# Merging of the combined-map copy into one instruction, coarser map signalling, and a split of the last pair's "away" rows over both accumulators and two engines

A Trainium2 kernel in raw Bass, reviewed for correctness before it was run.

## The reference

~~~python
import numpy as np
import jax
import jax.numpy as jnp
def _softmax(x, axis=-1):
    return jax.nn.softmax(x, axis=axis)
def _gelu(x):
    return jax.nn.gelu(x, approximate=True)
def _silu(x):
    return jax.nn.silu(x)
def _sigmoid(x):
    return jax.nn.sigmoid(x)
def _layernorm(x, axis=-1, eps=1e-05):
    m = jnp.mean(x, axis=axis, keepdims=True)
    v = jnp.var(x, axis=axis, keepdims=True)
    return (x - m) / jnp.sqrt(v + eps)
def _scatter_add(tgt, idx, src, axis=0):
    return tgt.at[idx].add(src)
def _segment_sum(src, seg, n):
    return jax.ops.segment_sum(src, seg, n)
kernel_name = 'mk_cond_resid_d2_seqx_r2_2fd003'
def setup_inputs(seed: int=0):
    np.random.seed(seed)
    _w = jnp.asarray
    def _rec_inputs():
        import jax
        import jax.numpy as jnp
        _rk = jax.random.key(seed)
        x = -7.109e-05 + 0.9999 * jax.random.normal(jax.random.fold_in(_rk, 1), (128, 128, 2048), jnp.float32)
        _lenS = 128 - jax.random.randint(jax.random.fold_in(_rk, 7), (128,), 0, max(1, 128 // 4) + 1, jnp.int32)
        _lenS2 = 128 - jax.random.randint(jax.random.fold_in(_rk, 8), (128,), 0, max(1, 128 // 4) + 1, jnp.int32)
        itok_B_0_15 = jax.random.randint(jax.random.fold_in(_rk, 11), (128,), 0, 16, jnp.int32)
        itok_B_0_31 = jax.random.randint(jax.random.fold_in(_rk, 12), (128,), 0, 32, jnp.int32)
        return (x, itok_B_0_15, itok_B_0_31)
    x, itok_B_0_15, itok_B_0_31 = _rec_inputs()
    def _L0_cond_setup():
        import jax, jax.numpy as jnp
        import numpy as np
        NUM_CONDITIONS = 16
        IN_CH = 128
        OUT_CH = 128
        B = 64
        T = 2048
        key = jax.random.key(seed)
        k_x, k_w, k_c = jax.random.split(key, 3)
        x = jax.random.normal(k_x, (B, IN_CH, T), dtype=jnp.float32)
        bound = float(np.sqrt(6.0 / IN_CH))
        weights = jax.random.uniform(k_w, (NUM_CONDITIONS, IN_CH, OUT_CH), dtype=jnp.float32, minval=-bound, maxval=bound)
        condition = jax.random.randint(k_c, (B,), 0, NUM_CONDITIONS, dtype=jnp.int64)
        return {'x': x, 'weights': weights, 'condition': condition}
    _L0_cond_all = _L0_cond_setup()
    _L0_cond_in = {k: v for k, v in _L0_cond_all.items() if k in ('weights',)}
    del _L0_cond_all
    def _L1_cond_setup():
        import jax, jax.numpy as jnp
        import numpy as np
        S, C, D = (32, 128, 128)
        B, T = (64, 2048)
        key = jax.random.key(seed)
        k_x, k_w, k_s = jax.random.split(key, 3)
        x = jax.random.normal(k_x, (B, C, T), dtype=jnp.float32)
        subjects = jax.random.randint(k_s, (B,), 0, S, dtype=jnp.int64)
        std = float(np.sqrt(2.0 / (C + D)))
        weights = jax.random.normal(k_w, (S, C, D), dtype=jnp.float32) * std * (1.0 / np.sqrt(C))
        biases = jnp.zeros((S, 1, D), dtype=jnp.float32)
        return {'x': x, 'subjects': subjects, 'weights': weights, 'biases': biases}
    _L1_cond_all = _L1_cond_setup()
    _L1_cond_in = {k: v for k, v in _L1_cond_all.items() if k in ('weights', 'biases')}
    del _L1_cond_all
    return {'x': x, 'itok_B_0_15': itok_B_0_15, 'itok_B_0_31': itok_B_0_31, 'L0_cond_weights': _L0_cond_in['weights'], 'L1_cond_weights': _L1_cond_in['weights'], 'L1_cond_biases': _L1_cond_in['biases']}
def reference(x, itok_B_0_15, itok_B_0_31, L0_cond_weights, L1_cond_weights, L1_cond_biases):
    import jax
    import jax.numpy as jnp
    def _L0_cond_ref(x, weights, condition):
        import jax, jax.numpy as jnp
        import numpy as np
        NUM_CONDITIONS = 16
        IN_CH = 128
        OUT_CH = 128
        B = 64
        T = 2048
        W = weights[condition]
        return jnp.einsum('bct,bcd->bdt', x, W)
    def _L1_cond_ref(x, subjects, weights, biases):
        import jax, jax.numpy as jnp
        import numpy as np
        S, C, D = (32, 128, 128)
        B, T = (64, 2048)
        w = weights[subjects]
        b = biases[subjects]
        out = jnp.einsum('bct,bcd->bdt', x, w)
        return out + jnp.transpose(b, (0, 2, 1))
    x = x + _L0_cond_ref(x, L0_cond_weights, itok_B_0_15)
    x = x + _L1_cond_ref(x, itok_B_0_31, L1_cond_weights, L1_cond_biases)
    return x
_drawn_inputs = setup_inputs
def setup_inputs(seed=0):
    import zlib
    import numpy as np
    out = dict(_drawn_inputs(seed))
    spreads = {'L1_cond_biases': (0.0, 0.1)}
    factors = {}
    for name, (base, spread) in spreads.items():
        noise = np.random.default_rng([zlib.crc32(name.encode()), seed]).standard_normal(out[name].shape)
        drawn = base * np.exp(spread * noise) if base else spread * noise
        out[name] = jnp.asarray(drawn.astype(out[name].dtype))
    for name, factor in factors.items():
        out[name] = (out[name] * factor).astype(out[name].dtype)
    return out
~~~

## The kernel before

This version passed the check below.

~~~python
import concourse.bass as bass
from concourse import mybir
from contextlib import ExitStack
def conditioned_residual_kernel(
    nc: bass.Bass,
    x: bass.AP,
    conds: bass.AP,
    w0T: bass.AP,
    w1: bass.AP,
    bias1: bass.AP,
    out: bass.AP,
):
    fp32 = mybir.dt.float32
    int32 = mybir.dt.int32
    ALU = mybir.AluOpType
    ACT = mybir.ActivationFunctionType
    POOL = mybir.EngineType.Pool
    B, C, T = x.shape
    S0, S1 = w0T.shape[1], w1.shape[1]
    HC = C // 2
    CHUNK = 512
    HALF = T // 2
    SLOTS = 8
    PAIRS = B // 2
    TURNS = PAIRS // SLOTS
    LOAD = 16
    x_pairs = x.rearrange("(q k) (i u) t -> q (k i) (u t)", k=2, u=2)
    out_pairs = out.rearrange("(q k) (i u) t -> q (k i) (u t)", k=2, u=2)
    AWAY = 4
    last_rows = out_pairs[PAIRS - 1, :, :].rearrange("(k r h e) f -> k h e r f", k=2, r=4, h=2)
    away_rows = out[B - 2, :, :].rearrange("(m e u) t -> e m u t", e=8, u=2)[AWAY, :, :, :]
    ctx = ExitStack()
    with ctx:
        def sb(name, shape, dt=fp32):
            return ctx.enter_context(nc.sbuf_tensor(name, shape, dt))
        def pb(name, shape):
            return ctx.enter_context(nc.psum_tensor(name, shape, fp32))
        def sem(name):
            return ctx.enter_context(nc.semaphore(name))
        cond_sb = sb("cond_sb", [1, 2, B], int32)
        cond_rep = sb("cond_rep", [S1, B], int32)
        row = sb("row", [S1, B], int32)
        onehot = sb("onehot", [S1, B])
        w0T_sb = sb("w0T_sb", [C, S0, C])
        w1_sb = sb("w1_sb", [C, S1, C])
        bias_sb = sb("bias_sb", [C, S1])
        biasT = sb("biasT", [S1, 2, HC])
        bias_of = sb("bias_of", [C, B])
        biasT_last = sb("biasT_last", [S1, C])
        biasT_away = sb("biasT_away", [S1, 16])
        bias_last = sb("bias_last", [C, 2])
        bias_away = sb("bias_away", [16, 2])
        last = sb("last", [C, 2 * T])
        spare = sb("spare", [C, T])
        aside = sb("aside", [5, 2, 32], int32)
        ident = sb("ident", [C, C])
        map0T = sb("map0T", [C, 2, 2, 2, HC])
        map1 = sb("map1", [C, 2, 2, 2, HC])
        both = sb("both", [C, 2, 2, C])
        both_away = sb("both_away", [HC, 2, 16])
        xt = sb("xt", [C, SLOTS, 2 * T])
        acc0 = pb("acc0", [C, T])
        acc1 = pb("acc1", [C, T])
        CB = T - CHUNK
        cond_loaded = sem("cond_loaded")
        rep_loaded = sem("rep_loaded")
        w0_loaded = sem("w0_loaded")
        w1_loaded = sem("w1_loaded")
        bias_loaded = sem("bias_loaded")
        zeroed = sem("zeroed")
        ident_ready = sem("ident_ready")
        row_ready = sem("row_ready")
        onehot_ready = sem("onehot_ready")
        turned = sem("turned")
        biasT_ready = sem("biasT_ready")
        picked = sem("picked")
        bias_ready = sem("bias_ready")
        maps_ready = [sem(f"maps_ready{s}") for s in range(SLOTS)]
        combined = sem("combined")
        both_ready = [sem(f"both_ready{s}") for s in range(SLOTS)]
        lo_done0 = sem("lo_done0")
        lo_done1 = sem("lo_done1")
        hi_done0 = sem("hi_done0")
        hi_done1 = sem("hi_done1")
        lo_out = [sem(f"lo_out{s}") for s in range(SLOTS)]
        hi_out = [sem(f"hi_out{s}") for s in range(SLOTS)]
        x_loaded = [sem(f"x_loaded{q}") for q in range(SLOTS)]
        stored = [sem(f"stored{q}") for q in range(SLOTS)]
        picked_last = sem("picked_last")
        picked_away = sem("picked_away")
        bias_last_ready = sem("bias_last_ready")
        bias_away_ready = sem("bias_away_ready")
        away_done = sem("away_done")
        away_out = sem("away_out")
        low_stored = [sem(f"low_stored{h}") for h in range(2)]
        mid_stored = [sem(f"mid_stored{h}") for h in range(2)]
        high_stored = [sem(f"high_stored{h}") for h in range(2)]
        aside_filled = [sem(f"aside_filled{h}") for h in range(2)]
        away_stored = [sem(f"away_stored{a}") for a in range(2)]
        w0T_v = w0T_sb[:, :, :].rearrange("p s (i u) -> p s u i", u=2)
        w1_v = w1_sb[:, :, :].rearrange("p s (i u) -> p s u i", u=2)
        ident_v = ident[:, :].rearrange("p (i u) -> p u i", u=2)
        block = ctx.enter_context(nc.Block())
        @block.sync
        def _(sp):
            sp.dma_start(w0T_sb[:, :, :], w0T).then_inc(w0_loaded, LOAD)
            sp.dma_start(w1_sb[:, :, :], w1).then_inc(w1_loaded, LOAD)
            for q in range(PAIRS):
                slot = q % SLOTS
                if q >= SLOTS:
                    sp.wait_ge(stored[slot], LOAD * (q // SLOTS))
                sp.dma_start(xt[:, slot, :], x_pairs[q, :, :]).then_inc(x_loaded[slot], LOAD)
        @block.gpsimd
        def _(pool):
            nc.gpsimd.memset(ident[:, :], 0.0).then_inc(zeroed, 1)
            nc.gpsimd.iota(row[:, :], [[0, B]], base=0, channel_multiplier=1).then_inc(row_ready, 1)
            pool.wait_ge(zeroed, 1)
            nc.gpsimd.affine_select(out=ident[:, :], in_=ident[:, :], compare_op=ALU.not_equal, fill=1.0, base=0,
                                    pattern=[[-1, C]], channel_multiplier=1).then_inc(ident_ready, 1)
            pool.wait_ge(ident_ready, 1)
            pool.wait_ge(cond_loaded, LOAD)
            pool.wait_ge(w0_loaded, LOAD)
            pool.wait_ge(w1_loaded, LOAD)
            GROUP = 16
            for b in range(B):
                if b % GROUP == 0:
                    _, i0 = nc.values_load_multi_w_load_instructions(
                        cond_sb[0:1, 0, b:b + GROUP], engines=[POOL], min_val=0, max_val=S0 - 1,
                        skip_runtime_bounds_check_because="conditions index the maps")
                    _, i1 = nc.values_load_multi_w_load_instructions(
                        cond_sb[0:1, 1, b:b + GROUP], engines=[POOL], min_val=0, max_val=S1 - 1,
                        skip_runtime_bounds_check_because="conditions index the maps")
                q, k = b // 2, b % 2
                if q >= 2 and k == 0:
                    pool.wait_ge(combined, q - 1)
                nc.gpsimd.tensor_tensor(map0T[:, q % 2, :, k, :], w0T_v[:, bass.ds(i0[b % GROUP], 1), :, :], ident_v, ALU.add)
                nc.gpsimd.tensor_tensor(map1[:, q % 2, k, :, :], w1_v[:, bass.ds(i1[b % GROUP], 1), :, :], ident_v,
                                        ALU.add).then_inc(maps_ready[q % SLOTS], 1)
            for h in range(2):
                nc.gpsimd.dma_start(aside[:, :, h * 16:(h + 1) * 16],
                                    row[0:5, 0:64].rearrange("p (a b) -> p a b", a=2)[:, :, 0:16]).then_inc(aside_filled[h], LOAD)
                if h == 0:
                    pool.wait_ge(hi_out[SLOTS - 1], 2 * TURNS)
                at = 32 * h
                nc.gpsimd.dma_start(last_rows[0, h, AWAY + 1:8, :, :],
                                    last[at + 4 * AWAY + 4:at + 32, :]).then_inc(mid_stored[h], LOAD)
                nc.gpsimd.dma_start(last_rows[1, h, :, :, :],
                                    last[HC + at:HC + at + 32, :]).then_inc(high_stored[h], LOAD)
        @block.tensor
        def _(pe):
            pe.wait_ge(bias_loaded, LOAD)
            pe.wait_ge(ident_ready, 1)
            nc.tensor.matmul(acc0[0:S1, 0:C], bias_sb[:, :], ident[:, :], start=True, stop=True).then_inc(turned, 1)
            pe.wait_ge(onehot_ready, 1)
            pe.wait_ge(biasT_ready, 1)
            nc.tensor.matmul(acc1[:, 0:B], biasT[:, :, :], onehot[:, :], start=True, stop=True).then_inc(picked, 1)
            nc.tensor.matmul(acc0[:, CHUNK:CHUNK + 2], biasT_last[:, :], onehot[:, B - 2:B], start=True, stop=True).then_inc(picked_last, 1)
            nc.tensor.matmul(acc1[0:16, CHUNK:CHUNK + 2], biasT_away[:, :], onehot[:, B - 2:B], start=True, stop=True).then_inc(picked_away, 1)
            def combine(slot, ready):
                pe.wait_ge(maps_ready[slot], ready)
                for u in range(2):
                    last = nc.tensor.matmul(acc1[:, CB + u * 2 * C:CB + (u + 1) * 2 * C],
                                            map0T[:, slot % 2, u, :, :], map1[:, slot % 2, :, :, :], start=True, stop=True)
                last.then_inc(combined, 1)
            def term(acc, k, u, buf, slot, j):
                return nc.tensor.matmul(acc[:, j * CHUNK:(j + 1) * CHUNK], both[k * HC:(k + 1) * HC, buf, u, :],
                                        xt[k * HC:(k + 1) * HC, slot, u * T + j * CHUNK:u * T + (j + 1) * CHUNK],
                                        start=u == 0, stop=u == 1)
            def pair(slot, outs, outs_before, next_maps, next_both, loads, begins, ends):
                buf = slot % 2
                prev, next = (slot - 1) % SLOTS, (slot + 1) % SLOTS
                if begins:
                    pe.wait_ge(both_ready[0], 1)
                pe.wait_ge(x_loaded[slot], loads)
                term(acc0, 0, 0, buf, slot, 0)
                term(acc1, 1, 0, buf, slot, 0)
                term(acc0, 0, 1, buf, slot, 0)
                term(acc1, 1, 1, buf, slot, 0)
                term(acc0, 0, 0, buf, slot, 1)
                term(acc1, 1, 0, buf, slot, 1)
                term(acc0, 0, 1, buf, slot, 1).then_inc(lo_done0, 1)
                term(acc1, 1, 1, buf, slot, 1).then_inc(lo_done1, 1)
                if not begins:
                    pe.wait_ge(hi_out[prev], outs_before)
                if not ends:
                    combine(next, next_maps)
                term(acc0, 0, 0, buf, slot, 2)
                term(acc1, 1, 0, buf, slot, 2)
                term(acc0, 0, 1, buf, slot, 2)
                term(acc1, 1, 1, buf, slot, 2)
                term(acc0, 0, 0, buf, slot, 3)
                if not ends:
                    pe.wait_ge(both_ready[next], next_both)
                term(acc1, 1, 0, buf, slot, 3)
                term(acc0, 0, 1, buf, slot, 3).then_inc(hi_done0, 1)
                if not ends:
                    pe.wait_ge(lo_out[slot], outs)
                term(acc1, 1, 1, buf, slot, 3).then_inc(hi_done1, 1)
            def group(twos, twos_before, twos_after, after, now, loads, begins, ends):
                for s in range(SLOTS):
                    wraps = s == SLOTS - 1
                    pair(s, twos, twos_before if s == 0 else twos, twos_after if wraps else twos,
                         after if wraps else now, loads, begins and s == 0, ends and wraps)
            pe.wait_ge(bias_ready, 1)
            pe.wait_ge(bias_last_ready, 1)
            pe.wait_ge(bias_away_ready, 1)
            combine(0, 2)
            group(2, 0, 4, 2, 1, LOAD, True, False)
            with pe.Fori(2, TURNS) as now:
                group(now * 2, now * 2 - 2, now * 2 + 2, now + 1, now, now * LOAD, False, False)
            group(2 * TURNS, 2 * TURNS - 2, 2 * TURNS + 2, TURNS + 1, TURNS, TURNS * LOAD, False, True)
            pe.wait_ge(lo_out[SLOTS - 1], 2 * TURNS)
            pe.wait_ge(hi_out[SLOTS - 1], 2 * TURNS)
            for j in range(T // CHUNK):
                for u in range(2):
                    away = nc.tensor.matmul(acc0[0:16, j * CHUNK:(j + 1) * CHUNK], both_away[:, u, :],
                                            xt[0:HC, SLOTS - 1, u * T + j * CHUNK:u * T + (j + 1) * CHUNK],
                                            start=u == 0, stop=u == 1)
            away.then_inc(away_done, 1)
        @block.vector
        def _(dve):
            dve.wait_ge(row_ready, 1)
            dve.wait_ge(rep_loaded, LOAD)
            nc.vector.tensor_tensor(onehot[:, :], cond_rep[:, :], row[:, :], ALU.is_equal).then_inc(onehot_ready, 1)
            dve.wait_ge(turned, 1)
            nc.vector.tensor_copy(biasT[:, :, :], acc0[0:S1, 0:C].rearrange("s (i u) -> s u i", u=2))
            nc.vector.tensor_copy(biasT_last[:, :].rearrange("c (u s r) -> c u r s", u=2, r=4),
                                  acc0[0:S1, 0:C].rearrange("c (r s u) -> c u r s", u=2, r=4))
            nc.vector.tensor_copy(biasT_away[:, :].rearrange("c (m u) -> c m u", u=2),
                                  acc0[0:S1, 0:C].rearrange("c (m e u) -> c e m u", e=8, u=2)[:, AWAY, :, :]).then_inc(biasT_ready, 1)
            dve.wait_ge(picked, 1)
            nc.vector.tensor_copy(bias_of[:, :], acc1[:, 0:B]).then_inc(bias_ready, 1)
            dve.wait_ge(picked_last, 1)
            nc.vector.tensor_copy(bias_last[:, :], acc0[:, CHUNK:CHUNK + 2]).then_inc(bias_last_ready, 1)
            dve.wait_ge(picked_away, 1)
            nc.vector.tensor_copy(bias_away[:, :], acc1[0:16, CHUNK:CHUNK + 2]).then_inc(bias_away_ready, 1)
            dve.wait_ge(bias_ready, 1)
            def even_out(to, bias, a):
                nc.vector.tensor_scalar(to[0:HC, a:a + HALF], acc0[0:HC, a:a + HALF], bias[0:HC, :], None, ALU.add)
                return nc.vector.tensor_scalar(to[0:HC, T + a:T + a + HALF], acc0[HC:C, a:a + HALF], bias[HC:C, :], None, ALU.add)
            for q in range(PAIRS):
                to, bias = xt[:, q % SLOTS, :], bias_of[:, 2 * q:2 * q + 1]
                if q == PAIRS - 1:
                    dve.wait_ge(bias_last_ready, 1)
                    to, bias = last[:, :], bias_last[:, 0:1]
                dve.wait_ge(lo_done0, q + 1)
                even_out(to, bias, 0).then_inc(lo_out[q % SLOTS], 1)
                dve.wait_ge(hi_done0, q + 1)
                even_out(to, bias, HALF).then_inc(hi_out[q % SLOTS], 1)
            dve.wait_ge(bias_away_ready, 1)
            dve.wait_ge(away_done, 1)
            nc.vector.tensor_scalar(spare[0:16, 0:HALF], acc0[0:16, 0:HALF], bias_away[:, 0:1], None, ALU.add)
            nc.vector.tensor_scalar(spare[HC:HC + 16, HALF:T], acc0[0:16, HALF:T], bias_away[:, 0:1], None,
                                    ALU.add).then_inc(away_out, 1)
        @block.scalar
        def _(act):
            act.dma_start(cond_sb[:, :, :], conds).then_inc(cond_loaded, LOAD)
            act.dma_start(bias_sb[:, :], bias1).then_inc(bias_loaded, LOAD)
            act.dma_start(cond_rep[:, :], conds[0:1, 1, :].to_broadcast([S1, B])).then_inc(rep_loaded, LOAD)
            act.wait_ge(bias_ready, 1)
            def copy_maps(q):
                act.wait_ge(combined, q + 1)
                crossed = acc1[:, CB:T].rearrange("p (u k c) -> p u k c", u=2, k=2)
                if q == PAIRS - 1:
                    for k in range(2):
                        for u in range(2):
                            nc.scalar.activation(
                                both[k * HC:(k + 1) * HC, 1, u, :].rearrange("p (v s r) -> p v r s", v=2, r=4),
                                crossed[k * HC:(k + 1) * HC, u, k, :].rearrange("p (v r s) -> p v r s", v=2, r=4), ACT.Identity)
                    for u in range(2):
                        copied = nc.scalar.activation(
                            both_away[:, u, :].rearrange("p (m v) -> p v m", v=2),
                            crossed[0:HC, u, 0, :].rearrange("p (v m e) -> p e v m", v=2, e=8)[:, AWAY, :, :], ACT.Identity)
                    copied.then_inc(both_ready[q % SLOTS], 1)
                    return
                nc.scalar.activation(both[0:HC, q % 2, :, :], crossed[0:HC, :, 0, :], ACT.Identity)
                nc.scalar.activation(both[HC:C, q % 2, :, :], crossed[HC:C, :, 1, :], ACT.Identity).then_inc(both_ready[q % SLOTS], 1)
            def odd_out(to, bias, v, a):
                return nc.scalar.activation(to[HC:C, v * T + a:v * T + a + HALF], acc1[v * HC:(v + 1) * HC, a:a + HALF],
                                            ACT.Identity, bias=bias[v * HC:(v + 1) * HC, :])
            copy_maps(0)
            for q in range(PAIRS):
                to, bias = xt[:, q % SLOTS, :], bias_of[:, 2 * q + 1:2 * q + 2]
                if q == PAIRS - 1:
                    act.wait_ge(bias_last_ready, 1)
                    to, bias = last[:, :], bias_last[:, 1:2]
                act.wait_ge(lo_done1, q + 1)
                odd_out(to, bias, 0, 0)
                if q < PAIRS - 1:
                    copy_maps(q + 1)
                odd_out(to, bias, 1, 0).then_inc(lo_out[q % SLOTS], 1)
                act.wait_ge(hi_done1, q + 1)
                odd_out(to, bias, 0, HALF)
                odd_out(to, bias, 1, HALF).then_inc(hi_out[q % SLOTS], 1)
                act.wait_ge(hi_out[q % SLOTS], 2 * (q // SLOTS + 1))
                if q < PAIRS - 1:
                    act.dma_start(out_pairs[q, :, :], to).then_inc(stored[q % SLOTS], LOAD)
            for h in range(2):
                act.dma_start(last_rows[0, h, 0:AWAY, :, :], last[32 * h:32 * h + 4 * AWAY, :]).then_inc(low_stored[h], LOAD)
            act.wait_ge(away_out, 1)
            for a in range(2):
                act.dma_start(away_rows[:, :, a * HALF:(a + 1) * HALF],
                              spare[a * HC:a * HC + 16, a * HALF:(a + 1) * HALF]).then_inc(away_stored[a], LOAD)
            for q in range(SLOTS):
                act.wait_ge(stored[q], LOAD * (TURNS if q < SLOTS - 1 else TURNS - 1))
            for h in range(2):
                act.wait_ge(low_stored[h], LOAD)
                act.wait_ge(aside_filled[h], LOAD)
                act.wait_ge(mid_stored[h], LOAD)
                act.wait_ge(high_stored[h], LOAD)
                act.wait_ge(away_stored[h], LOAD)
def kernel(x, itok_B_0_15, itok_B_0_31, L0_cond_weights, L1_cond_weights, L1_cond_biases):
    import numpy as _np
    import concourse.bacc as _bacc
    from concourse import mybir as _mybir
    from concourse.bass_utils import run_bass_kernel_spmd as _run
    laid_out = {
        "x": _np.asarray(x),
        "conds": _np.stack([_np.asarray(itok_B_0_15), _np.asarray(itok_B_0_31)])[None],
        "w0T": _np.asarray(L0_cond_weights).transpose(2, 0, 1),
        "w1": _np.asarray(L1_cond_weights).transpose(1, 0, 2),
        "bias1": _np.asarray(L1_cond_biases)[:, 0, :].transpose(1, 0),
    }
    nc = _bacc.Bacc("TRN2", target_bir_lowering=False, num_devices=1)
    arrays, args = {}, []
    for name, a in laid_out.items():
        a = _np.ascontiguousarray(a)
        arrays[f"in_{name}_dram"] = a
        args.append(nc.dram_tensor(f"in_{name}_dram", a.shape, _mybir.dt.from_np(a.dtype), kind="ExternalInput").ap())
    x = arrays["in_x_dram"]
    args.append(nc.dram_tensor("out_0_dram", x.shape, _mybir.dt.from_np(x.dtype), kind="ExternalOutput").ap())
    conditioned_residual_kernel(nc, *args)
    r = _run(nc, [arrays], core_ids=[0])
    return r.results[0]["out_0_dram"]
~~~

## The change

The change shortens the steady loop and the tail. One ScalarE activation now copies the whole combined bank into a `both` widened by a k axis, and `maps_ready` counts once per pair, with its wait placed earlier in TensorE's stream. In the tail, the sixteen "away" rows are computed in the low halves of `acc0` and `acc1` instead of across all of `acc0`. VectorE and ScalarE each drain one half under their own semaphores, so the final stores can start sooner.

~~~diff
--- before.py
+++ after.py
@@ -55,9 +55,9 @@
         aside = sb("aside", [5, 2, 32], int32)
         ident = sb("ident", [C, C])
         map0T = sb("map0T", [C, 2, 2, 2, HC])
         map1 = sb("map1", [C, 2, 2, 2, HC])
-        both = sb("both", [C, 2, 2, C])
+        both = sb("both", [C, 2, 2, 2, C])
         both_away = sb("both_away", [HC, 2, 16])
         xt = sb("xt", [C, SLOTS, 2 * T])
         acc0 = pb("acc0", [C, T])
         acc1 = pb("acc1", [C, T])
@@ -89,10 +89,10 @@
         picked_last = sem("picked_last")
         picked_away = sem("picked_away")
         bias_last_ready = sem("bias_last_ready")
         bias_away_ready = sem("bias_away_ready")
-        away_done = sem("away_done")
-        away_out = sem("away_out")
+        away_done = [sem(f"away_done{a}") for a in range(2)]
+        away_out = [sem(f"away_out{a}") for a in range(2)]
         low_stored = [sem(f"low_stored{h}") for h in range(2)]
         mid_stored = [sem(f"mid_stored{h}") for h in range(2)]
         high_stored = [sem(f"high_stored{h}") for h in range(2)]
         aside_filled = [sem(f"aside_filled{h}") for h in range(2)]
@@ -133,10 +133,11 @@
                 q, k = b // 2, b % 2
                 if q >= 2 and k == 0:
                     pool.wait_ge(combined, q - 1)
                 nc.gpsimd.tensor_tensor(map0T[:, q % 2, :, k, :], w0T_v[:, bass.ds(i0[b % GROUP], 1), :, :], ident_v, ALU.add)
-                nc.gpsimd.tensor_tensor(map1[:, q % 2, k, :, :], w1_v[:, bass.ds(i1[b % GROUP], 1), :, :], ident_v,
-                                        ALU.add).then_inc(maps_ready[q % SLOTS], 1)
+                added = nc.gpsimd.tensor_tensor(map1[:, q % 2, k, :, :], w1_v[:, bass.ds(i1[b % GROUP], 1), :, :], ident_v, ALU.add)
+                if k == 1:
+                    added.then_inc(maps_ready[q % SLOTS], 1)
             for h in range(2):
                 nc.gpsimd.dma_start(aside[:, :, h * 16:(h + 1) * 16],
                                     row[0:5, 0:64].rearrange("p (a b) -> p a b", a=2)[:, :, 0:16]).then_inc(aside_filled[h], LOAD)
                 if h == 0:
@@ -155,19 +156,18 @@
             pe.wait_ge(biasT_ready, 1)
             nc.tensor.matmul(acc1[:, 0:B], biasT[:, :, :], onehot[:, :], start=True, stop=True).then_inc(picked, 1)
             nc.tensor.matmul(acc0[:, CHUNK:CHUNK + 2], biasT_last[:, :], onehot[:, B - 2:B], start=True, stop=True).then_inc(picked_last, 1)
             nc.tensor.matmul(acc1[0:16, CHUNK:CHUNK + 2], biasT_away[:, :], onehot[:, B - 2:B], start=True, stop=True).then_inc(picked_away, 1)
-            def combine(slot, ready):
-                pe.wait_ge(maps_ready[slot], ready)
+            def combine(slot):
                 for u in range(2):
                     last = nc.tensor.matmul(acc1[:, CB + u * 2 * C:CB + (u + 1) * 2 * C],
                                             map0T[:, slot % 2, u, :, :], map1[:, slot % 2, :, :, :], start=True, stop=True)
                 last.then_inc(combined, 1)
             def term(acc, k, u, buf, slot, j):
-                return nc.tensor.matmul(acc[:, j * CHUNK:(j + 1) * CHUNK], both[k * HC:(k + 1) * HC, buf, u, :],
+                return nc.tensor.matmul(acc[:, j * CHUNK:(j + 1) * CHUNK], both[k * HC:(k + 1) * HC, buf, u, k, :],
                                         xt[k * HC:(k + 1) * HC, slot, u * T + j * CHUNK:u * T + (j + 1) * CHUNK],
                                         start=u == 0, stop=u == 1)
-            def pair(slot, outs, outs_before, next_maps, next_both, loads, begins, ends):
+            def pair(slot, outs, outs_before, next_count, loads, begins, ends):
                 buf = slot % 2
                 prev, next = (slot - 1) % SLOTS, (slot + 1) % SLOTS
                 if begins:
                     pe.wait_ge(both_ready[0], 1)
@@ -176,48 +176,50 @@
                 term(acc1, 1, 0, buf, slot, 0)
                 term(acc0, 0, 1, buf, slot, 0)
                 term(acc1, 1, 1, buf, slot, 0)
                 term(acc0, 0, 0, buf, slot, 1)
+                if not ends:
+                    pe.wait_ge(maps_ready[next], next_count)
                 term(acc1, 1, 0, buf, slot, 1)
                 term(acc0, 0, 1, buf, slot, 1).then_inc(lo_done0, 1)
                 term(acc1, 1, 1, buf, slot, 1).then_inc(lo_done1, 1)
                 if not begins:
                     pe.wait_ge(hi_out[prev], outs_before)
                 if not ends:
-                    combine(next, next_maps)
+                    combine(next)
                 term(acc0, 0, 0, buf, slot, 2)
                 term(acc1, 1, 0, buf, slot, 2)
                 term(acc0, 0, 1, buf, slot, 2)
                 term(acc1, 1, 1, buf, slot, 2)
                 term(acc0, 0, 0, buf, slot, 3)
                 if not ends:
-                    pe.wait_ge(both_ready[next], next_both)
+                    pe.wait_ge(both_ready[next], next_count)
                 term(acc1, 1, 0, buf, slot, 3)
                 term(acc0, 0, 1, buf, slot, 3).then_inc(hi_done0, 1)
                 if not ends:
                     pe.wait_ge(lo_out[slot], outs)
                 term(acc1, 1, 1, buf, slot, 3).then_inc(hi_done1, 1)
-            def group(twos, twos_before, twos_after, after, now, loads, begins, ends):
+            def group(twos, twos_before, after, now, loads, begins, ends):
                 for s in range(SLOTS):
                     wraps = s == SLOTS - 1
-                    pair(s, twos, twos_before if s == 0 else twos, twos_after if wraps else twos,
-                         after if wraps else now, loads, begins and s == 0, ends and wraps)
+                    pair(s, twos, twos_before if s == 0 else twos, after if wraps else now, loads, begins and s == 0, ends and wraps)
             pe.wait_ge(bias_ready, 1)
             pe.wait_ge(bias_last_ready, 1)
             pe.wait_ge(bias_away_ready, 1)
-            combine(0, 2)
-            group(2, 0, 4, 2, 1, LOAD, True, False)
+            pe.wait_ge(maps_ready[0], 1)
+            combine(0)
+            group(2, 0, 2, 1, LOAD, True, False)
             with pe.Fori(2, TURNS) as now:
-                group(now * 2, now * 2 - 2, now * 2 + 2, now + 1, now, now * LOAD, False, False)
-            group(2 * TURNS, 2 * TURNS - 2, 2 * TURNS + 2, TURNS + 1, TURNS, TURNS * LOAD, False, True)
-            pe.wait_ge(lo_out[SLOTS - 1], 2 * TURNS)
-            pe.wait_ge(hi_out[SLOTS - 1], 2 * TURNS)
+                group(now * 2, now * 2 - 2, now + 1, now, now * LOAD, False, False)
+            group(2 * TURNS, 2 * TURNS - 2, TURNS + 1, TURNS, TURNS * LOAD, False, True)
             for j in range(T // CHUNK):
+                acc, at = (acc0, acc1)[j // 2], j % 2 * CHUNK
                 for u in range(2):
-                    away = nc.tensor.matmul(acc0[0:16, j * CHUNK:(j + 1) * CHUNK], both_away[:, u, :],
+                    away = nc.tensor.matmul(acc[0:16, at:at + CHUNK], both_away[:, u, :],
                                             xt[0:HC, SLOTS - 1, u * T + j * CHUNK:u * T + (j + 1) * CHUNK],
                                             start=u == 0, stop=u == 1)
-            away.then_inc(away_done, 1)
+                if j % 2 == 1:
+                    away.then_inc(away_done[j // 2], 1)
         @block.vector
         def _(dve):
             dve.wait_ge(row_ready, 1)
             dve.wait_ge(rep_loaded, LOAD)
@@ -247,35 +249,32 @@
                 even_out(to, bias, 0).then_inc(lo_out[q % SLOTS], 1)
                 dve.wait_ge(hi_done0, q + 1)
                 even_out(to, bias, HALF).then_inc(hi_out[q % SLOTS], 1)
             dve.wait_ge(bias_away_ready, 1)
-            dve.wait_ge(away_done, 1)
-            nc.vector.tensor_scalar(spare[0:16, 0:HALF], acc0[0:16, 0:HALF], bias_away[:, 0:1], None, ALU.add)
-            nc.vector.tensor_scalar(spare[HC:HC + 16, HALF:T], acc0[0:16, HALF:T], bias_away[:, 0:1], None,
-                                    ALU.add).then_inc(away_out, 1)
+            dve.wait_ge(away_done[0], 1)
+            nc.vector.tensor_scalar(spare[0:16, 0:HALF], acc0[0:16, 0:HALF], bias_away[:, 0:1], None, ALU.add).then_inc(away_out[0], 1)
         @block.scalar
         def _(act):
             act.dma_start(cond_sb[:, :, :], conds).then_inc(cond_loaded, LOAD)
             act.dma_start(bias_sb[:, :], bias1).then_inc(bias_loaded, LOAD)
             act.dma_start(cond_rep[:, :], conds[0:1, 1, :].to_broadcast([S1, B])).then_inc(rep_loaded, LOAD)
             act.wait_ge(bias_ready, 1)
             def copy_maps(q):
                 act.wait_ge(combined, q + 1)
-                crossed = acc1[:, CB:T].rearrange("p (u k c) -> p u k c", u=2, k=2)
                 if q == PAIRS - 1:
+                    crossed = acc1[:, CB:T].rearrange("p (u k c) -> p u k c", u=2, k=2)
                     for k in range(2):
                         for u in range(2):
                             nc.scalar.activation(
-                                both[k * HC:(k + 1) * HC, 1, u, :].rearrange("p (v s r) -> p v r s", v=2, r=4),
+                                both[k * HC:(k + 1) * HC, 1, u, k, :].rearrange("p (v s r) -> p v r s", v=2, r=4),
                                 crossed[k * HC:(k + 1) * HC, u, k, :].rearrange("p (v r s) -> p v r s", v=2, r=4), ACT.Identity)
                     for u in range(2):
                         copied = nc.scalar.activation(
                             both_away[:, u, :].rearrange("p (m v) -> p v m", v=2),
                             crossed[0:HC, u, 0, :].rearrange("p (v m e) -> p e v m", v=2, e=8)[:, AWAY, :, :], ACT.Identity)
                     copied.then_inc(both_ready[q % SLOTS], 1)
                     return
-                nc.scalar.activation(both[0:HC, q % 2, :, :], crossed[0:HC, :, 0, :], ACT.Identity)
-                nc.scalar.activation(both[HC:C, q % 2, :, :], crossed[HC:C, :, 1, :], ACT.Identity).then_inc(both_ready[q % SLOTS], 1)
+                nc.scalar.activation(both[:, q % 2, :, :, :], acc1[:, CB:T], ACT.Identity).then_inc(both_ready[q % SLOTS], 1)
             def odd_out(to, bias, v, a):
                 return nc.scalar.activation(to[HC:C, v * T + a:v * T + a + HALF], acc1[v * HC:(v + 1) * HC, a:a + HALF],
                                             ACT.Identity, bias=bias[v * HC:(v + 1) * HC, :])
             copy_maps(0)
@@ -296,10 +295,13 @@
                 if q < PAIRS - 1:
                     act.dma_start(out_pairs[q, :, :], to).then_inc(stored[q % SLOTS], LOAD)
             for h in range(2):
                 act.dma_start(last_rows[0, h, 0:AWAY, :, :], last[32 * h:32 * h + 4 * AWAY, :]).then_inc(low_stored[h], LOAD)
-            act.wait_ge(away_out, 1)
+            act.wait_ge(bias_away_ready, 1)
+            act.wait_ge(away_done[1], 1)
+            nc.scalar.activation(spare[HC:HC + 16, HALF:T], acc1[0:16, 0:HALF], ACT.Identity, bias=bias_away[:, 0:1]).then_inc(away_out[1], 1)
             for a in range(2):
+                act.wait_ge(away_out[a], 1)
                 act.dma_start(away_rows[:, :, a * HALF:(a + 1) * HALF],
                               spare[a * HC:a * HC + 16, a * HALF:(a + 1) * HALF]).then_inc(away_stored[a], LOAD)
             for q in range(SLOTS):
                 act.wait_ge(stored[q], LOAD * (TURNS if q < SLOTS - 1 else TURNS - 1))
~~~

## The check

The check is the build for the chip, then a run in the instruction-level simulator with its race detector on. The run must end, and the outputs must be finite and agree with the reference within bounds. The ways it can end:

A. it passes
B. a data race: two accesses to the same memory (SBUF, PSUM or DRAM) that nothing orders, a PSUM bank conflict among them
C. a semaphore race: a wait that different increments can meet, or an increment or clear that is not ordered with a wait and can change what the wait sees
D. deadlock or hang: instructions wait on each other for ever, whether the build finds the cycle, the simulator stops, or the run times out
E. NaN or inf turns up in an output or on the way
F. wrong values: finite, but they differ from the reference by more than the check allows
G. a read of memory that was never written or still holds another tile's data, or an access out of bounds
H. the build refuses the kernel: no space, an operand or instruction that the hardware rules do not allow, or a check of the builder such as low-precision accumulation
I. the chip stops the program with an error

## The review, before the run

**Tail, PSUM reuse (least trusted).** The away matmuls now write `acc[0:16, at:at + CHUNK]` with `acc, at = (acc0, acc1)[j // 2], j % 2 * CHUNK`. That is `acc0[0:16, 0:1024]` for j = 0, 1 and `acc1[0:16, 0:1024]` for j = 2, 3.

The previous users of those bytes are the low-half drains of pair 63. VectorE runs `even_out(to, bias, 0)`, which reads `acc0[0:64, 0:1024]` and then the upper partitions. ScalarE runs `odd_out(to, bias, 0, 0)` and `odd_out(to, bias, 1, 0)`, which read `acc1`. Each drain ends in an increment of `lo_out[7]`, which reaches 16 when both are done.

In every other pair TensorE waits for that through `if not ends: pe.wait_ge(lo_out[slot], outs)`. Pair 63 has `ends` true, so the wait is skipped there. The old code made up for it with `pe.wait_ge(lo_out[SLOTS - 1], 2 * TURNS)` after the last group. The change deletes that line along with the `hi_out` wait.

Dropping `hi_out` is right, because the high halves are no longer overwritten. Dropping `lo_out` is not covered elsewhere. TensorE's remaining waits in pair 63 are `x_loaded[7]` at 128 and `hi_out[6]` at 16. The latter speaks only for pair 62. `both_ready[7]` was met during pair 62, and ScalarE issues `copy_maps(63)` before pair 63's drains. No path leads from either low drain of pair 63 to the away matmuls.

By time the overlap is unlikely. Eight fp32 matmuls of 512 columns stand between `lo_done0`/`lo_done1` and the first away matmul, and each drain is two instructions of 1024 columns. Values would probably be right, but a detector that follows semaphores sees a PSUM read and a PSUM write with no order. The Trainium skill's PSUM page also requires semaphore guarding per bank and quadrant.

**Away results.** `away_done[0]` follows j = 1 and `away_done[1]` follows j = 3. VectorE reads `acc0[0:16, 0:HALF]` after the first and ScalarE reads `acc1[0:16, 0:HALF]` after the second. Output columns HALF..T come from j = 2, 3, which is correct. Input and bias share partitions 0–15, and the output at partition 64 follows the pattern `odd_out` already uses. Each store waits for its own `away_out[a]`. Safe.

**`maps_ready`.** There is one increment per pair, on the k = 1 `map1` add. The three earlier Pool adds complete in order before it, as the old code already assumed for `map0T`. The wait is `now` inside a turn and `now + 1` on the wrap to slot 0. `combine(0)` has its own wait for 1, and the last pair has none. Counts match for turns 1, 2..7 and 8.

**Earlier wait, deadlock.** Maps of pair q+1 need `combined >= q`, which is the combine of pair q−1, issued during pair q−2. TensorE waits in pair q, so no cycle arises.

**`both`.** The bank holds columns u·256 + k·128 + c, and `both[:, q % 2, :, :, :]` is contiguous in (u, k, c). The flat copy therefore lands right, and `term` reads the diagonal block `both[k * HC:(k + 1) * HC, buf, u, k, :]`. The last pair writes only the diagonal blocks, and only those are read. Buffer reuse is ordered by `hi_done1`/`lo_done1` in ScalarE's program order. Bank 3 of `acc1` is guarded by `both_ready[next]` before chunk 3.

**Shapes.** The activation takes `[128, 512]` into `[128, 2, 2, 128]`. The element counts agree, and the passing version already mixed ranks in `tensor_tensor` and `matmul`. A small build risk remains.

**Space.** `both` grows from 2 KiB to 4 KiB per partition. The total is about 189 KiB, below the roughly 208 KiB usable that the Trainium skill's SBUF page gives. PSUM stays at eight banks.

**Numerics.** The arithmetic is unchanged. The off-diagonal copies are finite and unread.

Chances: A 9%, B 81%, C 2%, D 1%, E 0.5%, F 2%, G 0.5%, H 3.5%, I 0.5%.

Forecast: B.

## The result

The version failed with a data race.

~~~text
PsumBankConflict: PSUM bank conflict (core 0): DVE READ(acc0) and the earlier PE WRITE(acc0) both use PSUM bank 0, partitions 0-31, and nothing orders them: the earlier instruction is PE instruction #1158 and engine DVE is only synchronized with PE instructions through #1147. Two engines may not access one 2048-byte PSUM bank within the same 32-partition quadrant at the same time, reads included and whether or not their bytes overlap (here partitions 0-15 on PE and 0-63 on DVE): the bank is one single-ported RAM per partition and the hardware does not arbitrate. On trn2 the NEFF runs to completion and NRT reports TRAINIUM_NC_ERROR_TYPE_PSUM_COLLISION (NRT_EXEC_COMPLETED_WITH_ERR, code 1004), a colliding read can return corrupted data and a colliding Activation or DVE write is mostly dropped; measured for every pairing of a PE write, an Activation read or write and a DVE read or write in one block, clean across quadrants and across banks. Order the two with a semaphore wait, or put them on different banks. (neuron-cc's scheduler fences such pairs, in a pass concourse does not run; Tile serializes the accesses to each PSUM bank.)
Prior Instruction I-3154 :  PE Matmult out=[dt.float32@acc0_set:[[2048, 16], [1, 512]]] in=[dt.float32@xt_set+30720:[[32768, 64], [1, 512]], dt.float32@both_away_set+16:[[32, 64], [1, 16]]] start_tensor_calc=False stop_tensor_calc=True tile_size=(64, 32) tile_position=(0, 0) 
Current Instruction I-3557 : DVE TensorScalarPtr wait:S[lo_done0]>=64 out=[dt.float32@last_set:[[4096, 64], [1, 1024]]] in=[dt.float32@acc0_set:[[2048, 64], [1, 1024]], dt.float32@bias_last_set:[[2, 64], [1, 1]]] op0=AluOpType.add reverse0=False op1=AluOpType.bypass reverse1=False apply_transpose=False is_tensor_scalar_addr=False is_scalar_tensor_tensor=False is_tensor_tensor_scan=False negate_second_output=False 
~~~

## The repair

A later version passed the same check. Against the failing version:

~~~diff
--- before.py
+++ after.py
@@ -211,6 +211,7 @@
             with pe.Fori(2, TURNS) as now:
                 group(now * 2, now * 2 - 2, now + 1, now, now * LOAD, False, False)
             group(2 * TURNS, 2 * TURNS - 2, TURNS + 1, TURNS, TURNS * LOAD, False, True)
+            pe.wait_ge(lo_out[SLOTS - 1], 2 * TURNS)
             for j in range(T // CHUNK):
                 acc, at = (acc0, acc1)[j // 2], j % 2 * CHUNK
                 for u in range(2):
~~~

## Why

**The fault.** After the last `group(...)`, the change deletes `pe.wait_ge(lo_out[SLOTS - 1], 2 * TURNS)`. It still starts the away matmuls in the low halves, through `nc.tensor.matmul(acc[0:16, at:at + CHUNK], both_away[:, u, :],`. For j = 0 and 1 that is `acc0[0:16, 0:1024]`; for j = 2 and 3 it is `acc1[0:16, 0:1024]`.

The low halves still hold pair 63's results until VectorE and ScalarE have drained them. In the other pairs the guard is `pe.wait_ge(lo_out[slot], outs)` under `if not ends:`. Pair 63 has `ends` true and skips it, so the deleted line stood in for it there. The `hi_out[SLOTS - 1]` wait deleted beside it also came after those drains, by program order on each engine, so with both gone no wait tells TensorE that the two low drains are over.

**How the message arises.** The PE write takes `xt_set+30720` and `both_away_set+16`. Slot 7 starts at 7 · 4096 = 28672, and u = 1 adds 2048, which gives 30720. With the output at the start of `acc0`, this is the away matmul j = 0, u = 1.

The DVE read waits for `lo_done0` at 64, so q + 1 = 64 and q = 63. It is the first instruction of `even_out(to, bias, 0)`, reading `acc0[0:HC, 0:1024]` into `last`.

The instruction numbers fit a count in which waits carry no number of their own:
- #1147 is the pair-63 matmul with `.then_inc(lo_done0, 1)`.
- #1148 is the one with `.then_inc(lo_done1, 1)`.
- #1149 to #1156 are chunks 2 and 3.
- #1157 and #1158 are the away matmuls u = 0 and u = 1 of j = 0.

DVE therefore knows of PE only through #1147, and the write is #1158. In the other direction, PE's last news of the drains is `pe.wait_ge(hi_out[prev], outs_before)`: slot 6 at 16, which is pair 62. The two meet in bank 0, partitions 0–31.

**The repair.** The single added line puts `pe.wait_ge(lo_out[SLOTS - 1], 2 * TURNS)` between the last group and the away loop. Slot 7 is used in 8 turns, and each turn gives one increment from VectorE and one from ScalarE. The value 16 is reached only when both have finished the low drain of pair 63.

VectorE's increment sits on the second instruction of `even_out`, and ScalarE's on `odd_out(to, bias, 1, 0)`. The conflicting reads of partitions 0–63 come before these on the same engines. This is a real ordering of read before write, so it cures the fault rather than silencing the check. It covers the j = 2, 3 writes to `acc1` against ScalarE's `odd_out(to, bias, 0, 0)` as well.

No cycle is added. Pair 63's low drains depend on `lo_done0` and `lo_done1`, which TensorE raises before the new wait.

**What has nothing to do with it.** The repair leaves the wider `both`, the flat copy, the once-per-pair `maps_ready`, and the split `away_done` and `away_out` as they were, and that version passed. The deleted `hi_out` wait did not come back either. It guarded the high halves, which the away matmuls no longer touch.

**What is not settled.** The check names only the `acc0` pair; by the code the `acc1` pair was equally unordered, but no message shows it. "Earlier" for the PE write may be simulated time or only the detector's order. Whether the outputs would also have differed is not shown.

## On a chip

Yes, it can do harm: the Trainium skill's PSUM page says the hardware does not arbitrate, that a TensorE write overlapping a VectorE read in one bank and quadrant raises a collision error with status 1004, and that the read mostly returns wrong data. By the code, if the write came wholly before the drain, `last[0:16, 0:512]` would take away-row sums, and those rows are stored by `low_stored[0]`. Whether the two would meet in time on a chip was not run.

## The review in hindsight

The forecast was right, and the cause is the one the tool names. The deciding step was to ask who had last read `acc0[0:16, 0:1024]`, then to notice that `if not ends: pe.wait_ge(lo_out[slot], outs)` skips pair 63 and that the deleted line had stood in for it. Going through TensorE's remaining waits (`x_loaded[7]`, `hi_out[6]`, `both_ready[7]`) closed the other routes. Separating the harmless `hi_out` deletion from the harmful `lo_out` one matches the repair.

One step is weak: "By time the overlap is unlikely", followed by "Values would probably be right". It rests on counting instructions, with no duration for an fp32 matmul or a drain, and it assumes that the drain comes first. The message lists the PE write as the earlier of the two and the drain as the later. That may be only the detector's order, but it gives the guess no support. The count is also slightly loose: eight matmuls lie between the `lo_done1` matmul and the first away matmul, and nine after the `lo_done0` one.

The review could also have said that only the first instruction of each drain shares a quadrant with the away writes.

## What to carry to other kernels

When a change moves a computation to other PSUM banks, list the last access by every other engine to each bank it now writes, banks it already wrote before included, and find the wait that covers that access; waits that guarded the old place must be judged one by one. Look hard at the last trip of a peeled loop, where a flag such as `ends` turns off the wait that every other trip has. A wait that looks redundant after the loop may be the stand-in for it. Distance in instructions between a read and a write on two different engines orders nothing: guard PSUM by bank and quadrant with a semaphore.
